# A change to a kernel

A Trainium2 kernel in raw Bass. Each change is traced through the code before it is run; then its result is given, and at the end why.

## The inputs

From the reference program:

~~~python
kernel_name = 'mk_conv_seq_d1_conv_nchw256_r2_398f8d'
_drawn_inputs = setup_inputs
def setup_inputs(seed: int=0):
    np.random.seed(seed)
    _w = jnp.asarray
    def _rec_inputs():
        import jax
        import jax.numpy as jnp
        _gk = jax.random.key(seed)
        x = -0.0002928 + 1 * jax.random.normal(jax.random.fold_in(_gk, 1), (4, 128, 32, 32), jnp.float32)
        return x
    x = _rec_inputs()
    def _L0_conv_setup():
        import jax, jax.numpy as jnp
        import numpy as np
        EPS = 1e-05
        N_GROUPS = 4
        key = jax.random.key(seed)
        ks = jax.random.split(key, 4)
        B, C, H, W = (4, 128, 32, 32)
        x = jax.random.normal(ks[0], (B, C, H, W), dtype=jnp.float32)
        gn_gamma = jnp.ones((C,), dtype=jnp.float32)
        gn_beta = jnp.zeros((C,), dtype=jnp.float32)
        w_qkv = jax.random.normal(ks[1], (3 * C, C), dtype=jnp.float32) / np.sqrt(C)
        b_qkv = jnp.zeros((3 * C,), dtype=jnp.float32)
        w_out = jax.random.normal(ks[2], (C, C), dtype=jnp.float32) / np.sqrt(C)
        b_out = jnp.zeros((C,), dtype=jnp.float32)
        return {'x': x, 'gn_gamma': gn_gamma, 'gn_beta': gn_beta, 'w_qkv': w_qkv, 'b_qkv': b_qkv, 'w_out': w_out, 'b_out': b_out}
    _L0_conv_all = _L0_conv_setup()
    _L0_conv_in = {k: v for k, v in _L0_conv_all.items() if k in ('gn_gamma', 'gn_beta', 'w_qkv', 'b_qkv', 'w_out', 'b_out')}
    del _L0_conv_all
    return {'x': x, 'L0_conv_gn_gamma': _L0_conv_in['gn_gamma'], 'L0_conv_gn_beta': _L0_conv_in['gn_beta'], 'L0_conv_w_qkv': _L0_conv_in['w_qkv'], 'L0_conv_b_qkv': _L0_conv_in['b_qkv'], 'L0_conv_w_out': _L0_conv_in['w_out'], 'L0_conv_b_out': _L0_conv_in['b_out']}
def setup_inputs(seed=0):
    import zlib
    import numpy as np
    out = dict(_drawn_inputs(seed))
    spreads = {'L0_conv_gn_gamma': (1.0, 0.2),
     'L0_conv_gn_beta': (0.0, 0.1),
     'L0_conv_b_qkv': (0.0, 0.1),
     'L0_conv_b_out': (0.0, 0.1)}
    factors = {}
    for name, (base, spread) in spreads.items():
        noise = np.random.default_rng([zlib.crc32(name.encode()), seed]).standard_normal(out[name].shape)
        drawn = base * np.exp(spread * noise) if base else spread * noise
        out[name] = jnp.asarray(drawn.astype(out[name].dtype))
    for name, factor in factors.items():
        out[name] = (out[name] * factor).astype(out[name].dtype)
    return out
~~~

## The kernel

This version passes the check below. Lines that stand in the diff are not repeated here, as marked.

~~~python
import concourse.bass as bass
from concourse import mybir
from contextlib import ExitStack
def attention_kernel(nc, x, gamma, beta, w_qkv, b_qkv, w_out, b_out, out):
    fp32 = mybir.dt.float32
    fp32r = mybir.dt.float32r
    ALU = mybir.AluOpType
    ACT = mybir.ActivationFunctionType
    AX = mybir.AxisListType
    BATCHES, C, H, W = x.shape
    N = H * W
    GROUPS = 4
    CG = C // GROUPS
    EPS = 1e-5
    SCALE = float(C) ** -0.5
    HALF = 512
    HALVES = N // HALF
    BLOCKS = N // 128
    QB = HALF // 128
    KB = HALF // 128
    PAIR = BLOCKS // QB
    PJ = 6
    K0, K1, Q0, Q1, VA, VB = range(PJ)
    RING = 4
    x_v = x.rearrange("b c h w -> b c (h w)")
    out_v = out.rearrange("b c h w -> b c (h w)")
    ctx = ExitStack()
    with ctx:
        def sb(name, shape, dt=fp32):
            return ctx.enter_context(nc.sbuf_tensor(name, shape, dt))
        def ps(name, shape):
            return ctx.enter_context(nc.psum_tensor(name, shape, fp32))
        def sem(name):
            return ctx.enter_context(nc.semaphore(name))
        xs = sb("xs", [C, BATCHES * N])
        wqkv = sb("wqkv", [128, 3, C])
        wout = sb("wout", [128, C])
        vec_rows = sb("vec_rows", [6, C])
        vecs = sb("vecs", [C, 6])
        GAMMA, BETA, BQ, BK, BV, BOUT = (vecs[:, i:i + 1] for i in range(6))
        ident = sb("ident", [128, 128])
        group_mean = sb("group_mean", [128, 128])
        minus_half = sb("minus_half", [128, BATCHES])
        wq_hi, wq_lo = sb("wq_hi", [C, C], fp32r), sb("wq_lo", [C, C], fp32r)
        wk_hi, wk_lo = sb("wk_hi", [C, C], fp32r), sb("wk_lo", [C, C], fp32r)
        wout_t = sb("wout_t", [C, C])
        wv_out = sb("wv_out", [C, C])
        bq_scaled = sb("bq_scaled", [C, 1])
        out_bias = sb("out_bias", [C, 1])
        stats = sb("stats", [C, BATCHES * HALVES, 6])
        mean_var = sb("mean_var", [C, BATCHES, 2])
        dev = sb("dev", [C, BATCHES])
        spread = sb("spread", [C, BATCHES])
        var_eps = sb("var_eps", [C, BATCHES])
        rstd = sb("rstd", [C, BATCHES])
        norm_a = sb("norm_a", [C, BATCHES])
        shift = sb("shift", [C, BATCHES])
        norm_b = sb("norm_b", [C, BATCHES])
        y = sb("y", [C, N])
        y_hi, y_lo = sb("y_hi", [C, N], fp32r), sb("y_lo", [C, N], fp32r)
        y_keys = sb("y_keys", [C, N])
        q_hi, q_lo = sb("q_hi", [C, N], fp32r), sb("q_lo", [C, N], fp32r)
        k_hi, k_lo = sb("k_hi", [C, 2 * N], fp32r), sb("k_lo", [C, 2 * N], fp32r)
        v_hi, v_lo = sb("v_hi", [128, N], fp32r), sb("v_lo", [128, N], fp32r)
        neg_max = sb("neg_max", [128, BLOCKS])
        row_sum = sb("row_sum", [128, BLOCKS])
        inv_sum = sb("inv_sum", [128, BLOCKS])
        probs = sb("probs", [128, RING, N])
        pt_hi = sb("pt_hi", [128, 2, BLOCKS, HALF], fp32r)
        pt_lo = sb("pt_lo", [128, 2, BLOCKS, HALF], fp32r)
        result = sb("result", [C, 2, HALF])
        scores = ps("scores", [128, 2, N])
# ... lines 73 to 92 stand in the diff
        s_pj = sem("projected_ready")
        s_pj_hi = sem("projection_head_ready")
        s_pj_lo = sem("projection_tail_ready")
        s_scores = sem("scores_ready")
        s_max = sem("max_ready")
        s_exp = sem("exp_ready")
        s_inv = sem("inv_sum_ready")
        s_probs = sem("probs_normalised")
        s_turned = sem("probs_turned")
        s_pt_hi = sem("turned_head_ready")
        s_pt_lo = sem("turned_tail_ready")
        s_mixed = sem("mixed_chunk_done")
        s_result = sem("result_ready")
        s_stored = [sem("stored_even"), sem("stored_odd")]
        s_pool = sem("pool_go")
        block_ctx = ctx.enter_context(nc.Block())
        def wait(eng, s, value):
            if isinstance(value, int) and value <= 0:
                return
# ... lines 112 to 120 stand in the diff
                sp.dma_start(xs[:, b * N:(b + 1) * N], x_v[b]).then_inc(s_x[b], 16)
            def store(b, g):
                sp.wait_ge(s_result, PAIR_GROUPS * b + g + 1)
                sp.dma_start(out_v[b, :, g * HALF:(g + 1) * HALF] if isinstance(b, int) else
                             out_v[bass.ds(b, 1), :, g * HALF:(g + 1) * HALF].rearrange("b c n -> (b c) n"),
                             result[:, g, :]).then_inc(s_stored[g], 16)
            with sp.Fori(0, BATCHES) as b:
                for g in range(PAIR_GROUPS):
                    store(b, g)
            for g in range(PAIR_GROUPS):
                sp.wait_ge(s_stored[g], 16 * BATCHES)
        @block_ctx.gpsimd
        def _(pool):
            pool.memset(ident[:, :], 0.0).then_inc(s_const, 1)
            pool.memset(group_mean[:, :], 0.0).then_inc(s_const, 1)
            pool.memset(minus_half[:, :], -0.5).then_inc(s_const, 1)
            pool.wait_ge(s_const, 3)
            pool.affine_select(out=ident[:, :], in_=ident[:, :], compare_op=ALU.not_equal, fill=1.0,
                               base=0, pattern=[[-1, 128]], channel_multiplier=1).then_inc(s_const, 1)
            for g in range(GROUPS):
# ... lines 141 to 153 stand in the diff
                pool.wait_ge(s_inv, BLOCKS * b + i + 1)
# ... lines 155 to 180 stand in the diff
                act.dma_start(vec_rows[row:row + rows, :],
# ... lines 182 to 208 stand in the diff
                act.activation(probs[:, i % RING, :], scores[:, i % 2, :], ACT.Exp,
                               bias=neg_max[:, i:i + 1], accum_out=row_sum[:, i:i + 1]).then_inc(s_exp, 1)
            def turned_heads(b, i):
                g = i // QB
                if i % QB == 0:
                    wait(act, s_mixed, QB * (PAIR_GROUPS * b + g - 1))
                for j in range(2):
                    act.wait_ge(s_turned, 2 * (BLOCKS * b + i) + j + 1)
                    act.activation(pt_hi[:, g, j * KB:(j + 1) * KB, i % QB * 128:(i % QB + 1) * 128],
                                   turned[:, j, :].rearrange("p (k n) -> p k n", k=KB),
                                   ACT.Copy).then_inc(s_pt_hi, 1)
            act.wait_ge(s_wt, 1)
# ... lines 221 to 256 stand in the diff
                steps(b + 1, 0, QB)
            steps(BATCHES - 1, QB, BLOCKS, last=True)
# ... lines 259 to 315 stand in the diff
                dve.tensor_reduce(neg_max[:, i:i + 1], scores[:, i % 2, :], AX.X, ALU.max,
                                  negate=True).then_inc(s_max, 1)
            def inverse_sum(b, i):
                dve.wait_ge(s_exp, BLOCKS * b + i + 1)
                dve.reciprocal(inv_sum[:, i:i + 1], row_sum[:, i:i + 1]).then_inc(s_inv, 1)
            def turned_tails(b, i):
                g = i // QB
                for j in range(2):
                    dve.wait_ge(s_pt_hi, 2 * (BLOCKS * b + i) + j + 1)
                    at = (slice(None), g, slice(j * KB, (j + 1) * KB), slice(i % QB * 128, (i % QB + 1) * 128))
                    dve.tensor_tensor(pt_lo[at], turned[:, j, :].rearrange("p (k n) -> p k n", k=KB),
                                      pt_hi[at].bitcast(fp32), ALU.subtract).then_inc(s_pt_lo, 1)
            def results(b, g):
                group = PAIR_GROUPS * b + g
                dve.wait_ge(s_mixed, QB * (group + 1))
                if not isinstance(b, int) or b >= 1:
                    dve.wait_ge(s_stored[g], 16 * b)
# ... lines 333 to 391 stand in the diff
            steps(BATCHES - 1, QB, BLOCKS, last=True)
# ... lines 393 to 418 stand in the diff
                    for j in range(KB):
                        key = ((p - VA) * KB + j) * 128
                        mm = pe.matmul(projected[:, j * 128:(j + 1) * 128], y_keys[:, key:key + 128],
                                       wv_out[:, :], start=True, stop=True)
                mm.then_inc(s_pj, 1)
            def block_scores(b, i):
                if i == 0:
                    pe.wait_ge(s_pj_lo, PJ * b + Q0 + 1)
                if i == QB:
                    pe.wait_ge(s_pj_lo, PJ * b + Q1 + 1)
                wait(pe, s_exp, BLOCKS * b + i - 1)
                query = slice(i * 128, (i + 1) * 128)
                keys = [bass.ds(b % 2 * N + h * HALF, HALF) for h in range(HALVES)]
                to = [scores[:, i % 2, h * HALF:(h + 1) * HALF] for h in range(HALVES)]
                for h in range(HALVES):
                    pe.matmul(to[h], q_hi[:, query], k_hi[:, keys[h]], start=True, stop=False)
                    pe.matmul(to[h], q_hi[:, query], k_lo[:, keys[h]], start=False, stop=False)
                for h in range(HALVES):
                    mm = pe.matmul(to[h], q_lo[:, query], k_hi[:, keys[h]], start=False, stop=True)
                mm.then_inc(s_scores, 1)
            def turn(b, i):
                pe.wait_ge(s_probs, BLOCKS * b + i + 1)
                for j in range(2):
                    wait(pe, s_pt_lo, 2 * (BLOCKS * b + i - 1) + j + 1)
                    for k in range(KB):
                        key = (j * KB + k) * 128
                        mm = pe.transpose(turned[:, j, k * 128:(k + 1) * 128],
                                          probs[:, i % RING, key:key + 128], ident[:, :])
                    mm.then_inc(s_turned, 1)
            def mix(b, g, chunk):
                group = PAIR_GROUPS * b + g
                if chunk == 0:
                    wait(pe, s_result, group)
                if chunk % 2 == 0:
                    pe.wait_ge(s_pt_lo, 2 * (QB * group + QB - 1) + chunk // 2 + 1)
                    if g == 0:
                        pe.wait_ge(s_pj_lo, PJ * b + (VA, VB)[chunk // 2] + 1)
                for k in range(PAIR * chunk, PAIR * (chunk + 1)):
                    channels = slice(k * 128, (k + 1) * 128)
                    pe.matmul(mixed[:, :], v_hi[:, channels], pt_hi[:, g, k, :], start=(k == 0), stop=False)
                    pe.matmul(mixed[:, :], v_hi[:, channels], pt_lo[:, g, k, :], start=False, stop=False)
                    mm = pe.matmul(mixed[:, :], v_lo[:, channels], pt_hi[:, g, k, :], start=False,
                                   stop=(k == BLOCKS - 1))
                mm.then_inc(s_mixed, 1)
# ... lines 463 to 514 stand in the diff
            steps(BATCHES - 1, QB, BLOCKS, last=True)
# ... lines 516 to 525 stand in the diff
    import numpy as _np
    import concourse.bacc as _bacc
    from concourse import mybir as _mybir
    from concourse.bass_utils import run_bass_kernel_spmd as _run
    nc = _bacc.Bacc("TRN2", target_bir_lowering=False, num_devices=1)
    arrays, args = {}, []
    for name in _INS:
        a = _np.ascontiguousarray(inputs[name])
        arrays[f"in_{name}_dram"] = a
        args.append(nc.dram_tensor(f"in_{name}_dram", a.shape, _mybir.dt.from_np(a.dtype), kind="ExternalInput").ap())
    shape = inputs['x'].shape
    args.append(nc.dram_tensor("out_0_dram", shape, _mybir.dt.float32, kind="ExternalOutput").ap())
    attention_kernel(nc, *args)
    r = _run(nc, [arrays], core_ids=[0])
    return r.results[0]["out_0_dram"]
~~~

## The check

Each version is built for the chip and then run in the instruction-level simulator with its race detector on. The run must end, and the outputs must be finite and agree with the reference within bounds. A version can fail by a data race, a semaphore race, a deadlock, NaN or inf, wrong values, a read of memory that it has not written, or a refusal by the build. The simulator fills memory that was never written with NaN and refuses most reads of bytes that still belong to an earlier tile.

## Change 1, to the kernel above

~~~diff
--- before.py
+++ after.py
@@ -73,20 +73,29 @@
         turned = ps("turned", [128, 2, HALF])
         mixed = ps("mixed", [C, HALF])
         projected = ps("projected", [128, HALF])
+        FIRST_BANK = (projected, mixed, turned[:, 0, :], turned[:, 1, :])
         s_x = [sem(f"x_loaded{b}") for b in range(BATCHES)]
+        s_x_half = sem("second_half_of_first_x_loaded")
         s_w = sem("weights_loaded")
         s_vecs = sem("vectors_loaded")
         s_vecs_turned = sem("vectors_turned")
         s_vecs_ready = sem("vectors_ready")
         s_const = sem("constants_made")
-        s_stat = sem("stats_step")
-        s_gmean = sem("group_sums_ready")
+        s_step = sem("dve_step")
+        s_means = sem("channel_means_ready")
+        s_gmean = sem("group_means_ready")
+        s_spread = sem("channel_spreads_ready")
+        s_gvar = sem("group_variances_ready")
+        s_var_eps = sem("variance_eps_ready")
         s_rstd = sem("rstd_ready")
         s_norm = sem("norm_ready")
         s_wt = sem("weights_turned")
         s_wt_hi = sem("weight_heads_ready")
         s_wt_done = sem("weights_evacuated")
         s_y = sem("y_ready")
+        s_y_first = sem("half_of_first_y_ready")
+        s_y_hi_first = sem("half_of_first_y_head_ready")
+        s_y_lo_first = sem("half_of_first_y_tail_ready")
         s_y_hi = sem("y_head_ready")
         s_y_lo = sem("y_tail_ready")
         s_y_keys = sem("y_keys_ready")
@@ -112,9 +121,7 @@
             eng.wait_ge(s, value)
         @block_ctx.sync
         def _(sp):
-            for h in range(HALVES):
-                sp.dma_start(xs[:, h * HALF:(h + 1) * HALF],
-                             x_v[0, :, h * HALF:(h + 1) * HALF]).then_inc(s_x[0], 16)
+            sp.dma_start(xs[:, 0:HALF], x_v[0, :, 0:HALF]).then_inc(s_x[0], 16)
             sp.dma_start(wqkv[:, :, :], w_qkv.rearrange("(t p) c -> p t c", p=128)).then_inc(s_w, 16)
             sp.dma_start(wout[:, :], w_out).then_inc(s_w, 16)
             for b in range(1, BATCHES):
@@ -141,13 +148,11 @@
                 pool.wait_ge(s_const, 4 + g)
                 pool.memset(group_mean[g * CG:(g + 1) * CG, g * CG:(g + 1) * CG], 1.0 / CG).then_inc(s_const, 1)
             def rstd_of(lo, hi, n):
-                pool.wait_ge(s_stat, n)
+                pool.wait_ge(s_var_eps, n)
                 pool.tensor_tensor(rstd[:, lo:hi], var_eps[:, lo:hi], minus_half[:, lo:hi],
                                    ALU.pow).then_inc(s_rstd, 1)
             def y_tail(c):
-                pool.wait_ge(s_y_hi, c + 1)
-                if not isinstance(c, int) or c >= 1:
-                    pool.wait_ge(s_pj, PJ * c - PJ + Q1 + 1)
+                pool.wait_ge(s_y_hi, c)
                 pool.tensor_tensor(y_lo[:, :], y[:, :], y_hi[:, :].bitcast(fp32),
                                    ALU.subtract).then_inc(s_y_lo, 1)
             def normalise(b, i):
@@ -155,26 +160,27 @@
                 pool.sem_inc(s_pool, 1)
                 pool.tensor_scalar(probs[:, i % RING, :], probs[:, i % RING, :], inv_sum[:, i:i + 1], 1.0,
                                    ALU.mult, ALU.mult).then_inc(s_probs, 1)
-            rstd_of(0, 1, STAT_VAR_FIRST)
-            y_tail(0)
-            rstd_of(1, BATCHES, STAT_VAR_REST)
+            rstd_of(0, 1, 1)
             normalise(0, 0)
             normalise(0, 1)
-            def steps(b, lo, hi, last=False):
+            def steps(b, lo, hi, last=False, first=False):
                 for i in range(lo, hi):
+                    if i == 3:
+                        y_tail(b + 1)
                     if i + 2 < BLOCKS:
                         normalise(b, i + 2)
                     elif not last:
                         normalise(b + 1, i + 2 - BLOCKS)
-                    if i == 1:
-                        y_tail(b + 1)
-            steps(0, 0, QB)
+                    if first and i == 0:
+                        rstd_of(1, BATCHES, 2)
+            steps(0, 0, QB, first=True)
             with pool.Fori(0, BATCHES - 1) as b:
                 steps(b, QB, BLOCKS)
                 steps(b + 1, 0, QB)
             steps(BATCHES - 1, QB, BLOCKS, last=True)
         @block_ctx.scalar
         def _(act):
+            act.dma_start(xs[:, HALF:N], x_v[0, :, HALF:N]).then_inc(s_x_half, 16)
             row = 0
             for v in (gamma, beta, b_qkv, b_out):
                 rows = v.shape[0] // C
@@ -182,27 +188,27 @@
                               v.rearrange("(t c) -> t c", c=C)).then_inc(s_vecs, 16)
                 row += rows
             def y_head(c):
-                act.wait_ge(s_y, c + 1)
-                if not isinstance(c, int) or c >= 1:
-                    act.wait_ge(s_pj, PJ * c - PJ + Q1 + 1)
+                act.wait_ge(s_y, c)
+                act.wait_ge(s_pj, PJ * c - PJ + Q1 + 1)
                 act.activation(y_hi[:, :], y[:, :], ACT.Copy).then_inc(s_y_hi, 1)
             def keep_y(c):
-                act.wait_ge(s_y, c + 1)
+                wait(act, s_y, c)
                 if not isinstance(c, int) or c >= 1:
                     act.wait_ge(s_pj, PJ * c)
                 act.activation(y_keys[:, :], y[:, :], ACT.Copy).then_inc(s_y_keys, 1)
-            def projection_head(c, p):
+            def projection_head(c, p, bank=projected):
                 act.wait_ge(s_pj, PJ * c + p + 1)
+                bank = bank[:, 0:HALF]
                 if p in (K0, K1):
                     half = bass.ds(c % 2 * N + (p - K0) * HALF, HALF)
-                    act.activation(k_hi[:, half], projected[:, :], ACT.Identity, bias=BK).then_inc(s_pj_hi, 1)
+                    act.activation(k_hi[:, half], bank, ACT.Identity, bias=BK).then_inc(s_pj_hi, 1)
                 elif p in (Q0, Q1):
                     half = bass.ds((p - Q0) * HALF, HALF)
-                    act.activation(q_hi[:, half], projected[:, :], ACT.Identity,
+                    act.activation(q_hi[:, half], bank, ACT.Identity,
                                    bias=bq_scaled[:, :]).then_inc(s_pj_hi, 1)
                 else:
                     half = bass.ds((p - VA) * HALF, HALF)
-                    act.activation(v_hi[:, half], projected[:, :], ACT.Copy).then_inc(s_pj_hi, 1)
+                    act.activation(v_hi[:, half], bank, ACT.Copy).then_inc(s_pj_hi, 1)
             def exponentials(b, i):
                 act.wait_ge(s_max, BLOCKS * b + i + 1)
                 wait(act, s_turned, 2 * (BLOCKS * b + i - RING + 1))
@@ -221,36 +227,35 @@
             act.activation(wq_hi[:, :], turned[:, 0, 0:C], ACT.Copy, scale=SCALE).then_inc(s_wt_hi, 1)
             act.wait_ge(s_wt, 2)
             act.activation(wk_hi[:, :], turned[:, 1, 0:C], ACT.Copy).then_inc(s_wt_hi, 1)
-            y_head(0)
+            for h in range(HALVES):
+                half = slice(h * HALF, (h + 1) * HALF)
+                act.wait_ge(s_y_first, h + 1)
+                act.activation(y_hi[:, half], y[:, half], ACT.Copy).then_inc(s_y_hi_first, 1)
             act.wait_ge(s_wt_done, 3)
+            for p in (K0, K1, Q0, Q1):
+                projection_head(0, p, FIRST_BANK[p])
+            exponentials(0, 0)
             keep_y(0)
-            for p in (K0, K1, Q0):
-                projection_head(0, p)
-            exponentials(0, 0)
-            projection_head(0, Q1)
             exponentials(0, 1)
-            def steps(b, lo, hi, last=False):
+            def steps(b, lo, hi, last=False, first=False):
                 for i in range(lo, hi):
+                    if i == 4:
+                        projection_head(b, VB)
+                    if i == 5 and not last:
+                        projection_head(b + 1, K1)
                     turned_heads(b, i)
+                    if i == 2:
+                        projection_head(b, VA)
+                    if i in (4, 5, 7) and not last:
+                        projection_head(b + 1, {4: K0, 5: Q0, 7: Q1}[i])
                     if i + 2 < BLOCKS:
                         exponentials(b, i + 2)
                     elif not last:
                         exponentials(b + 1, i + 2 - BLOCKS)
-                    if i == 0:
+                    if i == 2:
                         y_head(b + 1)
-                    if i == 2:
-                        projection_head(b, VA)
-                    if i == 3:
-                        projection_head(b, VB)
-                    if not last:
-                        if i == 4:
-                            projection_head(b + 1, K0)
-                            projection_head(b + 1, K1)
-                        if i == 5:
-                            projection_head(b + 1, Q0)
-                            keep_y(b + 1)
-                        if i == 7:
-                            projection_head(b + 1, Q1)
+                    if i == 6 and not last:
+                        keep_y(b + 1)
             steps(0, 0, QB)
             with act.Fori(0, BATCHES - 1) as b:
                 steps(b, QB, BLOCKS)
@@ -259,57 +264,69 @@
         @block_ctx.vector
         def _(dve):
             steps_done = [0]
-            def link(ins):
+            def step(ins):
                 steps_done[0] += 1
-                ins.then_inc(s_stat, 1)
-                dve.wait_ge(s_stat, steps_done[0])
-            def channel_stats(b):
-                dve.wait_ge(s_x[b], 32 if b == 0 else 16)
-                for h in range(HALVES):
-                    link(dve.bn_stats(stats[:, b * HALVES + h, :],
-                                      xs[:, b * N + h * HALF:b * N + (h + 1) * HALF]))
-                link(dve.bn_aggr(mean_var[:, b, :], stats[:, b * HALVES:(b + 1) * HALVES, :]
-                                 .rearrange("p a k -> p (a k)")))
-            def group_norm(lo, hi, n):
-                gm, gv = projected[:, lo:hi], projected[:, 8 + lo:8 + hi]
+                ins.then_inc(s_step, 1)
+            def own_steps():
+                dve.wait_ge(s_step, steps_done[0])
+            def half_stats(b, h):
+                if b > 0:
+                    dve.wait_ge(s_x[b], 16)
+                else:
+                    dve.wait_ge((s_x[0], s_x_half)[h], 16)
+                step(dve.bn_stats(stats[:, b * HALVES + h, :],
+                                  xs[:, b * N + h * HALF:b * N + (h + 1) * HALF]))
+            def channel_stats(lo, hi):
+                own_steps()
+                for b in range(lo, hi):
+                    mm = dve.bn_aggr(mean_var[:, b, :], stats[:, b * HALVES:(b + 1) * HALVES, :]
+                                     .rearrange("p a k -> p (a k)"))
+                    mm.then_inc(s_means, 1)
+            def channel_spreads(lo, hi, n, sums):
                 dve.wait_ge(s_gmean, n)
-                link(dve.tensor_tensor(dev[:, lo:hi], mean_var[:, lo:hi, 0], gm, ALU.subtract))
-                link(dve.tensor_tensor(spread[:, lo:hi], dev[:, lo:hi], dev[:, lo:hi], ALU.mult))
-                link(dve.tensor_tensor(spread[:, lo:hi], spread[:, lo:hi], mean_var[:, lo:hi, 1], ALU.add))
-                dve.wait_ge(s_gmean, n + 1)
-                link(dve.tensor_scalar(var_eps[:, lo:hi], gv, EPS, None, ALU.add))
-                assert steps_done[0] == (STAT_VAR_FIRST if lo == 0 else STAT_VAR_REST)
-                dve.wait_ge(s_rstd, (n + 1) // 2)
-                if lo == 0:
-                    dve.wait_ge(s_vecs_turned, 1)
-                    dve.tensor_copy(vecs[:, :], mixed[:, C:C + 6]).then_inc(s_vecs_ready, 1)
-                    dve.wait_ge(s_vecs_ready, 1)
-                link(dve.tensor_scalar(norm_a[:, lo:hi], rstd[:, lo:hi], GAMMA, None, ALU.mult))
-                link(dve.tensor_tensor(shift[:, lo:hi], norm_a[:, lo:hi], gm, ALU.mult))
+                step(dve.tensor_tensor(dev[:, lo:hi], mean_var[:, lo:hi, 0], sums[:, lo:hi], ALU.subtract))
+                own_steps()
+                step(dve.tensor_tensor(spread[:, lo:hi], dev[:, lo:hi], dev[:, lo:hi], ALU.mult))
+                own_steps()
+                dve.tensor_tensor(spread[:, lo:hi], spread[:, lo:hi], mean_var[:, lo:hi, 1],
+                                  ALU.add).then_inc(s_spread, 1)
+            def variances(lo, hi, n, sums):
+                dve.wait_ge(s_gvar, n)
+                dve.tensor_scalar(var_eps[:, lo:hi], sums[:, 8 + lo:8 + hi], EPS, None,
+                                  ALU.add).then_inc(s_var_eps, 1)
+            def coefficients(lo, hi, n, sums):
+                dve.wait_ge(s_rstd, n)
+                step(dve.tensor_scalar(norm_a[:, lo:hi], rstd[:, lo:hi], GAMMA, None, ALU.mult))
+                own_steps()
+                step(dve.tensor_tensor(shift[:, lo:hi], norm_a[:, lo:hi], sums[:, lo:hi], ALU.mult))
+                own_steps()
                 dve.tensor_scalar(norm_b[:, lo:hi], shift[:, lo:hi], -1.0, BETA,
                                   ALU.mult, ALU.add).then_inc(s_norm, 1)
-                dve.wait_ge(s_norm, (n + 1) // 2)
+                dve.wait_ge(s_norm, n)
             def normalised(c, source):
-                if not isinstance(c, int) or c >= 1:
-                    dve.wait_ge(s_y_lo, c)
-                    dve.wait_ge(s_y_keys, c)
+                if isinstance(c, int) and c == 1:
+                    dve.wait_ge(s_y_lo_first, HALVES)
+                else:
+                    dve.wait_ge(s_y_lo, c - 1)
+                dve.wait_ge(s_y_keys, c)
                 dve.tensor_scalar(y[:, :], xs[:, bass.ds(source * N, N)], norm_a[:, bass.ds(source, 1)],
                                   norm_b[:, bass.ds(source, 1)], ALU.mult, ALU.add).then_inc(s_y, 1)
-            def projection_tail(c, p):
+            def projection_tail(c, p, bank=projected):
                 dve.wait_ge(s_pj_hi, PJ * c + p + 1)
+                bank = bank[:, 0:HALF]
                 if p in (K0, K1):
                     half = bass.ds(c % 2 * N + (p - K0) * HALF, HALF)
-                    dve.scalar_tensor_tensor(out=k_lo[:, half], in0=projected[:, :], scalar=BK,
+                    dve.scalar_tensor_tensor(out=k_lo[:, half], in0=bank, scalar=BK,
                                              in1=k_hi[:, half].bitcast(fp32), op0=ALU.add,
                                              op1=ALU.subtract).then_inc(s_pj_lo, 1)
                 elif p in (Q0, Q1):
                     half = bass.ds((p - Q0) * HALF, HALF)
-                    dve.scalar_tensor_tensor(out=q_lo[:, half], in0=projected[:, :], scalar=bq_scaled[:, :],
+                    dve.scalar_tensor_tensor(out=q_lo[:, half], in0=bank, scalar=bq_scaled[:, :],
                                              in1=q_hi[:, half].bitcast(fp32), op0=ALU.add,
                                              op1=ALU.subtract).then_inc(s_pj_lo, 1)
                 else:
                     half = bass.ds((p - VA) * HALF, HALF)
-                    dve.tensor_tensor(v_lo[:, half], projected[:, :], v_hi[:, half].bitcast(fp32),
+                    dve.tensor_tensor(v_lo[:, half], bank, v_hi[:, half].bitcast(fp32),
                                       ALU.subtract).then_inc(s_pj_lo, 1)
             def maximum(b, i):
                 dve.wait_ge(s_scores, BLOCKS * b + i + 1)
@@ -333,59 +350,80 @@
                 dve.scalar_tensor_tensor(out=result[:, g, :], in0=mixed[:, :], scalar=out_bias[:, :],
                                          in1=xs[:, bass.ds(b * N + g * HALF, HALF)], op0=ALU.add,
                                          op1=ALU.add).then_inc(s_result, 1)
-            channel_stats(0)
-            group_norm(0, 1, 1)
-            normalised(0, 0)
+            half_stats(0, 0)
+            half_stats(0, 1)
+            channel_stats(0, 1)
+            dve.wait_ge(s_vecs_turned, 1)
+            dve.tensor_copy(vecs[:, :], mixed[:, C:C + 6]).then_inc(s_vecs_ready, 1)
+            channel_spreads(0, 1, 1, projected)
             dve.wait_ge(s_wt_hi, 1)
             dve.scalar_tensor_tensor(out=wq_lo[:, :], in0=turned[:, 0, 0:C], scalar=SCALE,
                                      in1=wq_hi[:, :].bitcast(fp32), op0=ALU.mult,
                                      op1=ALU.subtract).then_inc(s_wt_done, 1)
+            variances(0, 1, 1, projected)
             dve.wait_ge(s_wt_hi, 2)
             dve.tensor_tensor(wk_lo[:, :], turned[:, 1, 0:C], wk_hi[:, :].bitcast(fp32),
                               ALU.subtract).then_inc(s_wt_done, 1)
+            dve.wait_ge(s_vecs_ready, 1)
             dve.tensor_scalar(bq_scaled[:, :], BQ, SCALE, None, ALU.mult).then_inc(s_wt_done, 1)
             dve.wait_ge(s_wt, 3)
             dve.tensor_copy(wout_t[:, :], mixed[:, 0:C]).then_inc(s_wt_done, 1)
-            for p in (K0, K1, Q0):
-                projection_tail(0, p)
+            coefficients(0, 1, 1, projected)
+            for h in range(HALVES):
+                half = slice(h * HALF, (h + 1) * HALF)
+                dve.tensor_scalar(y[:, half], xs[:, half], norm_a[:, 0:1], norm_b[:, 0:1],
+                                  ALU.mult, ALU.add).then_inc(s_y_first, 1)
+            for h in range(HALVES):
+                half = slice(h * HALF, (h + 1) * HALF)
+                dve.wait_ge(s_y_hi_first, h + 1)
+                dve.tensor_tensor(y_lo[:, half], y[:, half], y_hi[:, half].bitcast(fp32),
+                                  ALU.subtract).then_inc(s_y_lo_first, 1)
+            half_stats(1, 0)
+            projection_tail(0, K0, FIRST_BANK[K0])
+            projection_tail(0, K1, FIRST_BANK[K1])
+            projection_tail(0, Q0, FIRST_BANK[Q0])
+            projection_tail(0, Q1, FIRST_BANK[Q1])
+            half_stats(1, 1)
+            half_stats(2, 0)
+            maximum(0, 0)
             dve.wait_ge(s_wt, 4)
             dve.tensor_copy(wv_out[:, :], scores[:, 1, 0:C]).then_inc(s_wt_done, 1)
             dve.tensor_tensor(out_bias[:, :], scores[:, 1, C:C + 1], BOUT, ALU.add).then_inc(s_wt_done, 1)
-            maximum(0, 0)
-            projection_tail(0, Q1)
             inverse_sum(0, 0)
+            half_stats(2, 1)
             maximum(0, 1)
-            for b in range(1, BATCHES):
-                channel_stats(b)
+            half_stats(3, 0)
             inverse_sum(0, 1)
-            group_norm(1, BATCHES, 3)
-            def steps(b, lo, hi, last=False):
+            half_stats(3, 1)
+            channel_stats(1, BATCHES)
+            def steps(b, lo, hi, last=False, first=False):
                 for i in range(lo, hi):
                     ahead = (b, i + 2) if i + 2 < BLOCKS else (b + 1, i + 2 - BLOCKS)
+                    if i == 4:
+                        projection_tail(b, VB)
+                    if i == 5 and not last:
+                        projection_tail(b + 1, K1)
                     if i + 2 < BLOCKS or not last:
                         maximum(*ahead)
                     turned_tails(b, i)
+                    if i == 2:
+                        projection_tail(b, VA)
+                    if i in (4, 5, 7) and not last:
+                        projection_tail(b + 1, {4: K0, 5: Q0, 7: Q1}[i])
                     if i + 2 < BLOCKS or not last:
                         inverse_sum(*ahead)
-                    if i == 0:
+                    if first and i == 0:
+                        channel_spreads(1, BATCHES, 2, mixed)
+                        variances(1, BATCHES, 2, mixed)
+                    if first and i == 1:
+                        coefficients(1, BATCHES, 2, mixed)
+                    if i == 2:
                         normalised(b + 1, (b + 1) % BATCHES)
-                    if i == 2:
-                        projection_tail(b, VA)
-                    if i == 3:
-                        projection_tail(b, VB)
-                        if not isinstance(b, int) or b >= 1:
-                            results(b - 1, 1)
-                    if not last:
-                        if i == 4:
-                            projection_tail(b + 1, K0)
-                            projection_tail(b + 1, K1)
-                        if i == 5:
-                            projection_tail(b + 1, Q0)
-                        if i == 7:
-                            projection_tail(b + 1, Q1)
+                    if i == 3 and not first:
+                        results(b - 1, 1)
                     if i == 7:
                         results(b, 0)
-            steps(0, 0, QB)
+            steps(0, 0, QB, first=True)
             with dve.Fori(0, BATCHES - 1) as b:
                 steps(b, QB, BLOCKS)
                 steps(b + 1, 0, QB)
@@ -393,26 +431,28 @@
             results(BATCHES - 1, 1)
         @block_ctx.tensor
         def _(pe):
-            def group_sums(lo, hi, stat_mean, stat_var):
-                pe.wait_ge(s_stat, stat_mean)
-                pe.matmul(projected[:, lo:hi], group_mean[:, :], mean_var[:, lo:hi, 0],
+            def group_means(lo, hi, sums):
+                pe.wait_ge(s_means, hi)
+                pe.matmul(sums[:, lo:hi], group_mean[:, :], mean_var[:, lo:hi, 0],
                           start=True, stop=True).then_inc(s_gmean, 1)
-                pe.wait_ge(s_stat, stat_var)
-                pe.matmul(projected[:, 8 + lo:8 + hi], group_mean[:, :], spread[:, lo:hi],
-                          start=True, stop=True).then_inc(s_gmean, 1)
+            def group_variances(lo, hi, n, sums):
+                pe.wait_ge(s_spread, n)
+                pe.matmul(sums[:, 8 + lo:8 + hi], group_mean[:, :], spread[:, lo:hi],
+                          start=True, stop=True).then_inc(s_gvar, 1)
             def split_product(to, w_hi, w_lo, m_hi, m_lo):
                 pe.matmul(to, w_hi, m_hi, start=True, stop=False)
                 pe.matmul(to, w_hi, m_lo, start=False, stop=False)
                 return pe.matmul(to, w_lo, m_hi, start=False, stop=True)
-            def projection(c, p):
-                wait(pe, s_pj_lo, PJ * c + p)
-                if p == K0:
-                    pe.wait_ge(s_y_lo, c + 1)
+            def projection(c, p, bank=projected):
+                if bank is projected:
+                    wait(pe, s_pj_lo, PJ * c + p)
+                if p == K0 and not isinstance(c, int):
+                    pe.wait_ge(s_y_lo, c)
                 if p in (K0, K1, Q0, Q1):
                     h = (p - K0) % 2
                     w_hi, w_lo = (wk_hi, wk_lo) if p in (K0, K1) else (wq_hi, wq_lo)
                     half = slice(h * HALF, (h + 1) * HALF)
-                    mm = split_product(projected[:, :], w_hi[:, :], w_lo[:, :], y_hi[:, half], y_lo[:, half])
+                    mm = split_product(bank[:, 0:HALF], w_hi[:, :], w_lo[:, :], y_hi[:, half], y_lo[:, half])
                 else:
                     if p == VA:
                         pe.wait_ge(s_y_keys, c + 1)
@@ -463,52 +503,48 @@
             pe.wait_ge(s_const, 4 + GROUPS)
             pe.wait_ge(s_vecs, 64)
             pe.transpose(mixed[:, C:C + 6], vec_rows[:, :], ident[0:6, 0:6]).then_inc(s_vecs_turned, 1)
+            group_means(0, 1, projected)
             pe.wait_ge(s_w, 32)
             pe.transpose(turned[:, 0, 0:C], wqkv[:, 0, :], ident[:, :]).then_inc(s_wt, 1)
             pe.transpose(turned[:, 1, 0:C], wqkv[:, 1, :], ident[:, :]).then_inc(s_wt, 1)
             pe.transpose(mixed[:, 0:C], wout[:, :], ident[:, :]).then_inc(s_wt, 1)
-            group_sums(0, 1, STAT_MEAN_FIRST, STAT_VAR_FIRST - 1)
+            group_variances(0, 1, 1, projected)
             pe.wait_ge(s_norm, 1)
-            pe.wait_ge(s_wt_done, 2)
-            projection(0, K0)
-            projection(0, K1)
             pe.wait_ge(s_wt_done, 4)
+            pe.wait_ge(s_y_lo_first, 1)
+            projection(0, K0, FIRST_BANK[K0])
+            pe.wait_ge(s_y_lo_first, 2)
+            for p in (K1, Q0, Q1):
+                projection(0, p, FIRST_BANK[p])
             pe.matmul(scores[:, 1, 0:C], wqkv[:, 2, :], wout_t[:, :], start=True, stop=True)
             pe.matmul(scores[:, 1, C:C + 1], wout_t[:, :], BV, start=True, stop=True).then_inc(s_wt, 1)
-            projection(0, Q0)
             block_scores(0, 0)
-            projection(0, Q1)
             pe.wait_ge(s_wt_done, 6)
             block_scores(0, 1)
-            pe.wait_ge(s_pj_lo, Q1 + 1)
-            group_sums(1, BATCHES, STAT_MEAN_REST, STAT_VAR_REST - 1)
-            def steps(b, lo, hi, last=False):
+            def steps(b, lo, hi, last=False, first=False):
                 for i in range(lo, hi):
+                    if first and i == 0:
+                        group_means(1, BATCHES, mixed)
                     if i + 2 < BLOCKS:
                         block_scores(b, i + 2)
                     elif not last:
                         block_scores(b + 1, i + 2 - BLOCKS)
-                    if i == 4 and not last:
-                        projection(b + 1, K0)
                     turn(b, i)
+                    if first and i == 0:
+                        group_variances(1, BATCHES, 2, mixed)
                     if i == 2:
-                        if isinstance(b, int) and b == 0:
-                            pe.wait_ge(s_norm, 2)
                         projection(b, VA)
+                    if i in (4, 5, 7) and not last:
+                        projection(b + 1, {4: K0, 5: Q0, 7: Q1}[i])
                     if i >= QB:
                         mix(b, 0, i - QB)
-                    elif not isinstance(b, int) or b >= 1:
+                    elif not first:
                         mix(b - 1, 1, i)
                     if i == 3:
                         projection(b, VB)
-                    if not last:
-                        if i == 4:
-                            projection(b + 1, K1)
-                        if i == 5:
-                            projection(b + 1, Q0)
-                        if i == 7:
-                            projection(b + 1, Q1)
-            steps(0, 0, QB)
+                    if i == 4 and not last:
+                        projection(b + 1, K1)
+            steps(0, 0, QB, first=True)
             with pe.Fori(0, BATCHES - 1) as b:
                 steps(b, QB, BLOCKS)
                 steps(b + 1, 0, QB)
@@ -516,10 +552,6 @@
             for chunk in range(QB):
                 mix(BATCHES - 1, 1, chunk)
 PAIR_GROUPS = 2
-STAT_MEAN_FIRST = 3
-STAT_VAR_FIRST = STAT_MEAN_FIRST + 4
-STAT_MEAN_REST = STAT_VAR_FIRST + 2 + 3 * 3
-STAT_VAR_REST = STAT_MEAN_REST + 4
 _INS = ['x', 'L0_conv_gn_gamma', 'L0_conv_gn_beta', 'L0_conv_w_qkv', 'L0_conv_b_qkv', 'L0_conv_w_out',
         'L0_conv_b_out']
 def kernel(**inputs):
~~~

### Trace

1. The diff, hunk by hunk.
- Declarations: `FIRST_BANK` names four banks for batch 0's K0, K1, Q0, Q1. `s_stat` splits into `s_step`, `s_means`, `s_spread`, `s_gvar`, `s_var_eps`; `s_x_half` and three half-of-y semaphores are new.
- sync: only the first half of x[0] loads there. scalar: the second half loads first, into `s_x_half`.
- gpsimd: `y_tail(0)` goes; `y_tail(b + 1)` moves to i == 3; the second `rstd_of` moves into the first step.
- scalar: y heads by halves; heads take a `bank`; positions in `steps` change.
- vector: stats by halves, the `vecs` copy moved early, y and y_lo by halves, second group norm in steps 0 and 1 through `mixed`.
- tensor: group means and variances split; batch 0's projections use four banks; projection order in `steps` changes.
- The STAT constants go.

2. Do the new counts reach their targets? `channel_stats(0, 1)` gives `s_means` 1 and `(1, BATCHES)` gives 4; `group_means` waits for `hi`, 1 and 4. `s_spread`, `s_gvar`, `s_var_eps`, `s_rstd` and `s_norm` each count 1 then 2, as n says. `own_steps` waits for every increment traced so far, only by Vector instructions. Both bn_stats halves finish before `bn_aggr`. The `dev`, `spread` and `norm_a` chains have a wait at each same-engine read.

3. x[0]: `dve.wait_ge((s_x[0], s_x_half)[h], 16)` uses one semaphore per load, so a partial count from the other DMA cannot meet it. Later readers on Vector follow both waits, and batches 1 to 3 keep `s_x[b]`.

4. First y. Vector writes y halves (`s_y_first` 1, 2), Scalar writes y_hi (`s_y_hi_first` 1, 2), Vector writes y_lo (`s_y_lo_first` 1, 2). Tensor waits 1 before K0 and 2 before K1, Q0, Q1; K0 and Q0 need only half 0. `keep_y(0)` has `wait(act, s_y, 0)`, which returns, yet Scalar already waited for `s_y_first` 2. Every half is written before it is read.

5. Later y. `s_y` now counts from c = 1. `normalised(1)` waits `s_y_lo_first` 2 and `s_y_keys` 1; c = 2 waits `s_y_lo` 1 and `s_y_keys` 2; c = 4 waits 3 and 4. `y_tail(1)` gives `s_y_lo` 1, and `keep_y(3)` gives `s_y_keys` 4. `y_tail` lost its `s_pj` wait, but `y_head(c)` waits `PJ * c - PJ + Q1 + 1` before raising `s_y_hi`, so PE's last read of the old y_lo still comes first.

6. FIRST_BANK: Q0 and Q1 overwrite `turned`, K1 overwrites `mixed`. Of their earlier readers on Vector, wq_lo, wk_lo and wout_t increment `s_wt_done` to 4 with bq_scaled, and `pe.wait_ge(s_wt_done, 4)` precedes K0. Scalar's wq_hi and wk_hi reads precede through `s_wt_hi`. `projected` is last read by `shift`, before `s_norm` 1, also awaited. Slices `bank[:, 0:HALF]` are 512 fp32 values, one bank.

7. After FIRST_BANK: `group_means(1, BATCHES, mixed)` follows `block_scores(0, 0)`, which waited `s_pj_lo` 3, past the K1 tail. `turn(0, 0)` waits `s_probs`, which depends on `s_inv`, from a Vector instruction after the Q1 tail; the Trainium skill states that the Vector queue is strict FIFO. The first `mix` into `mixed` waits `s_pt_lo` 7, from `turned_tails(0, 3)`, two steps after `coefficients` read `mixed`.

8. Can step 0 stall? PE: means, scores(0,2), turn(0,0), variances waiting `s_spread` 2. Vector before that needs `maximum(0, 2)`, `turned_tails(0, 0)` and `inverse_sum(0, 2)`; Scalar serves these with `turned_heads(0, 0)` and `exponentials(0, 2)`. All precede PE's wait. GpSimd reaches `rstd_of(1, BATCHES, 2)` after `normalise(0, 2)`, which needs `s_inv` 3, already available. Vector's `coefficients` at i == 1 does not block scores(0,3), issued by PE after the variances. No cycle.

9. A middle trip: PE issues VA at i = 2, VB at the end of 3, K0 and K1 in 4, Q0 in 5, Q1 in 7. Scalar and Vector take VB at the start of 4, K0 after the turned work of 4, K1 at the start of 5, Q0 later in 5. Orders match, and each PE wait `PJ * c + p` has its tail earlier on Vector. `y_tail(b + 1)` at GpSimd step 3 follows `y_head` at Scalar step 2, before PE's K0 wait. VA overwrites v_hi channels k = 0..3 after `mix(b - 1, 1, 0)` and `(.., 1)`; VB comes after chunk 3. In the last call lo = 4 and `last` suppresses b + 1.

10. Return to start-up and the moved `vecs` copy: `dve.tensor_copy(vecs[:, :], mixed[:, C:C + 6])` waits `s_vecs_turned` 1 and reads bank `mixed`. Which PE write follows in that bank? After the vecs transpose come `group_means(0, 1, projected)` (waits `s_means` 1), `s_w` 32, two transposes into `turned`, then `pe.transpose(mixed[:, 0:C], wout[:, :], ...)`. Does a wait there prove the copy done?

11. `s_means` 1 comes from `bn_aggr`, which stands before the copy on Vector. `s_w` comes from DMAs. `s_vecs_ready`, the copy's increment, is awaited only by Vector. The first PE wait that implies the copy is `s_spread` in `group_variances`, after the wout transpose. So copy and transpose are unordered. Before the change the copy stood after `dve.wait_ge(s_rstd, (n + 1) // 2)`, which depended on `group_sums`, issued after that transpose; the move removed this ordering.

12. The bytes differ: columns 128..133 are read and 0..127 written. Both lie in one 2 KiB bank and all four quadrants. The Trainium skill states that a TensorE write and a VectorE read in one bank and quadrant collide even at disjoint columns, and that guarding must be by bank. Values would stay right in a serial run, since columns 128..133 are not rewritten until K1. In typical timing the six-column copy starts with group_means and is probably over before the third transpose, so only an ordering-based, bank-wide detector is sure to report it.

13. Weighing: counts, halves, bank reuse after `s_wt_done` and the step order all close, and no stall, uninitialised read or illegal operand appears. The one open place is the `vecs` read of bank `mixed` against the wout transpose. The forecast is a data race by PSUM bank conflict, with a pass the alternative if the check judges bytes or actual overlap only.

Verdict before the run: it fails with a data race (chance of passing: 42 in 100).

### Result

The version failed with a data race.

~~~text
PsumBankConflict: PSUM bank conflict (core 0): DVE READ(mixed) and the earlier PE WRITE(mixed) both use PSUM bank 6, partitions 0-31, and nothing orders them: the earlier instruction is PE instruction #5 and engine DVE is only synchronized with PE instructions through #1.
Prior Instruction I-905 :  PE Matmult out=[dt.float32@mixed_set:[[512, 128], [1, 128]]] in=[dt.float32@ident_set:[[128, 128], [1, 128]], dt.float32@wout_set:[[128, 128], [1, 128]]] start_tensor_calc=True stop_tensor_calc=True is_transpose=True tile_size=(128, 128) tile_position=(0, 0)  update:S[weights_turned]++1
Current Instruction I-504 : DVE TensorCopy wait:S[vectors_turned]>=1 out=[dt.float32@vecs_set:[[6, 128], [1, 6]]] in=[dt.float32@mixed_set+128:[[512, 128], [1, 6]]]  update:S[vectors_ready]++1
~~~

## Trying a fix

Steps 10 to 12 found it: I-905 is the `wout` transpose, PE instruction #5; I-504 is the `vecs` copy, whose engine DVE is synchronized only through PE #1. Bank 6 holds `mixed`. A repair must make PE await `s_vecs_ready` before that transpose.

~~~diff
--- before.py
+++ after.py
@@ -508,4 +508,5 @@
             pe.transpose(turned[:, 0, 0:C], wqkv[:, 0, :], ident[:, :]).then_inc(s_wt, 1)
             pe.transpose(turned[:, 1, 0:C], wqkv[:, 1, :], ident[:, :]).then_inc(s_wt, 1)
+            pe.wait_ge(s_vecs_ready, 1)
             pe.transpose(mixed[:, 0:C], wout[:, :], ident[:, :]).then_inc(s_wt, 1)
             group_variances(0, 1, 1, projected)
~~~

The copy's own increment now precedes the transpose, so the read of bank 6 ends before the write. The wait cannot stall: the copy needs only `s_vecs_turned` and the statistics before it, none of which depends on the `wout` transpose. No semaphore count changes. The remaining risk is a second conflict hidden behind the first; the later uses of `mixed`, `turned` and `projected` are ordered by `s_wt_done`, `s_norm`, `s_pj_lo` and `s_pt_lo`, so a pass is likely. Chance of passing: 85 in 100.

The patched version passed the check.

The run confirms the diagnosis: one wait on `s_vecs_ready` before the `wout` transpose passes the check. The patched version was not run on a chip. The patch cures the fault and gives up the overlap of the copy with that transpose; the two transposes into `turned` may still overlap it. The sentence that a repair must make PE await `s_vecs_ready` is too strict: from the code, a wait by Vector for `s_wt` 3 ahead of the copy would order the pair too; that was not run. The list of semaphores given before the run is incomplete: `turn(0, 0)` follows the Q1 tail in `turned` through `s_probs`, as step 7 says, and `group_variances` waits for `s_spread` before it writes `mixed`.

## Why change 1 failed

The Trainium skill's PSUM page gives the rule: guard by bank and quadrant, disjoint columns included. Before the change the copy followed the `s_gmean` and `s_rstd` waits, behind `group_sums`, which PE issued after the `wout` transpose. If the two overlap in time, a chip raises `PSUM_COLLISION` and the read can be wrong; whether they would overlap was not run.

The trace in hindsight. Steps 11 and 12 decided it, by the missing order and the bank rule. Step 12 also guessed at timing: the copy "is probably over before the third transpose". The message lists that transpose as the earlier instruction, so the record does not support the guess. The counts recompute correctly: `s_means` 1 and 4, `s_wt_done` 4, `s_pt_lo` 7, `s_y_keys` 4. Step 13's doubt, a pass "if the check judges bytes or actual overlap only", is settled: the check reports unordered accesses by bank. Step 1 counts `s_gvar` among the parts of `s_stat`; it takes over the second `s_gmean` increment of each `group_sums` call, which TensorE raises, and the verdict does not depend on it. The pass of the patched version agrees with steps 2 to 9, which found no other fault.

To carry over. When an engine's PSUM access is moved ahead of waits it used to follow, list every access by the other engines to the same bank and quadrants, reads and disjoint columns included, and find the wait, on either engine, that orders each one against it.
